# A change to a kernel

A Trainium2 kernel in Tile for eight cores. Each change is traced through the code before it is run; then its result is given, and at the end why.

## The inputs

From the reference program:

~~~python
kernel_name = 'mk_conv_attn_hybrid_d2_conv_nchw384_r4_2e5aeb'
~~~

The reference program's inputs, by name, type and shape, before any split over the cores:

~~~text
x: bfloat16 [32, 96, 32, 32]
L0_conv_qkv_w: bfloat16 [96, 288]
L0_conv_proj_w: bfloat16 [96, 96]
L0_conv_proj_b: bfloat16 [96]
L0_conv_ln_g: bfloat16 [96]
L0_conv_ln_b: bfloat16 [96]
L0_conv_fc1_w: bfloat16 [96, 384]
L0_conv_fc1_b: bfloat16 [384]
L0_conv_fc2_w: bfloat16 [384, 96]
L0_conv_fc2_b: bfloat16 [96]
L1_attn_Wk: bfloat16 [96, 96]
L1_attn_Wq: bfloat16 [96, 96]
L1_attn_Wv: bfloat16 [96, 96]
L1_attn_Wp: bfloat16 [96, 96]
L1_attn_bp: bfloat16 [96]
L1_ffn_W1: bfloat16 [384, 96]
L1_ffn_b1: bfloat16 [384]
L1_ffn_W2: bfloat16 [96, 384]
L1_ffn_b2: bfloat16 [96]
~~~

## The kernel

This version passes the check below. Parts that the changes do not touch are left out, as marked.

~~~python
import math
import concourse.bass as bass
from concourse import mybir
from concourse.masks import make_identity
AF = mybir.ActivationFunctionType
ALU = mybir.AluOpType
AX = mybir.AxisListType
BF = mybir.dt.bfloat16
F32 = mybir.dt.float32
ET = mybir.EngineType
C = 96
L = 1024
NW = 4
G8 = [list(range(8))]
# ... lines 15 to 17 left out
def blocks(nc, t, bs, val, dtype_fill=0.0):
    n = t.shape[1] // bs
    nc.gpsimd.memset(t, val)
    v = t.rearrange("p (n b) -> p n b", b=bs)
    nc.gpsimd.affine_select(out=v, in_=v, pattern=[[-bs, n], [0, bs]], compare_op=ALU.is_ge, fill=0.0, base=0, channel_multiplier=1)
    nc.gpsimd.affine_select(out=v, in_=v, pattern=[[bs, n], [0, bs]], compare_op=ALU.is_ge, fill=0.0, base=bs - 1, channel_multiplier=-1)
def bins():
    return [
        [(0, 0, 512)],
        [(0, 512, 512)],
        [(1, 128, 512)],
        [(2, 256, 512)],
        [(1, 640, 384), (3, 384, 128)],
        [(2, 768, 256), (6, 768, 256)],
        [(3, 512, 512)],
        [(4, 512, 512)],
        [(5, 640, 384), (7, 896, 128)],
    ]
def kernel(tc, ins, outs):
    nc = tc.nc
    out = outs[0]
    pid = nc.sync.partition_id()
    with (
        tc.sbuf_pool(name="cst", bufs=1) as cst,
        tc.sbuf_pool(name="wk", bufs=2) as wk,
        tc.sbuf_pool(name="w1", bufs=1) as w1,
        tc.sbuf_pool(name="sm", bufs=3) as sm,
        tc.sbuf_pool(name="pt", bufs=6) as ptp,
# ... lines 46 to 52 stand in the diff
class Kern:
    def __init__(self, tc, nc, ins, out, pid, cst, wk, w1, sm, ptp, mp, sp, opp):
        self.__dict__.update(locals())
        self.S = {}
    def mtile(self, shape, dt=F32):
        t = self.mp.tile([128, 512] if dt == F32 else [128, 1024], dt, name="mps", tag="m")
        return t
    def consts0(self):
        nc, cst, ins = self.nc, self.cst, self.ins
        self.x = []
        xv = ins["x"].rearrange("b c h w -> b c (h w)")
        for w in range(NW):
            t = cst.tile([C, L], BF, name=f"x{w}")
            self.x.append(t)
        nc.sync.dma_start(self.x[0][:], xv[bass.ds(self.pid, 1)].rearrange("b c f -> (b c) f"))
        def load(name, shape, src, eng=nc.sync):
            t = cst.tile(shape, BF, name=name)
            eng.dma_start(t[:], src)
            return t
        self.qkvw = load("qkvw", [C, 288], ins["L0_conv_qkv_w"][:, :])
        self.fc1w = load("fc1w", [C, 384], ins["L0_conv_fc1_w"][:, :], nc.gpsimd)
# ... lines 74 to 80 stand in the diff
        for w in range(1, NW):
            nc.sync.dma_start(self.x[w][:], xv[bass.ds(self.pid + 8 * w, 1)].rearrange("b c f -> (b c) f"))
        wqkv = cst.tile([C, 3, C], BF, name="wqkv")
        for i, n in enumerate(["L1_attn_Wq", "L1_attn_Wk", "L1_attn_Wv"]):
            nc.sync.dma_start(wqkv[:, i, :], ins[n][:, :])
        self.wqkv = wqkv
        self.wp = load("wp", [C, C], ins["L1_attn_Wp"][:, :])
        self.w1r = load("w1r", [76, 5, C], ins["L1_ffn_W1"][0:380, :].rearrange("(g r) c -> r g c", g=5))
        self.w2r = load("w2r", [C, 384], ins["L1_ffn_W2"][:, :])
# ... lines 90 to 96 stand in the diff
        blocks(nc, self.gnm[:], 3, 1.0 / 3)
        self.hm = cst.tile([C, C], F32, name="hm")
        blocks(nc, self.hm[:], 12, 2.0 / math.pi)
        self.onec = cst.tile([128, 1], BF, name="onec")
        nc.vector.memset(self.onec[:], 1.0)
        self.cen = cst.tile([C, C], F32, name="cen")
        nc.gpsimd.memset(self.cen[:], -1.0 / C)
        nc.gpsimd.affine_select(out=self.cen[:], in_=self.cen[:], pattern=[[-1, C]], compare_op=ALU.not_equal, fill=1.0 - 1.0 / C, base=0, channel_multiplier=1)
    def consts1(self):
# ... lines 106 to 112 stand in the diff
        p = self.mtile(None)
        nc.tensor.matmul(p[:C, 0:384], self.cen[:], fc1g[:], start=True, stop=True)
        self.fc1c = cst.tile([C, 384], BF, name="fc1c")
        V.tensor_copy(self.fc1c[:], p[:C, 0:384])
        p = self.mtile(None)
        for k in range(3):
            nc.tensor.matmul(p[:, k : k + 1], self.fc1w[:, 128 * k : 128 * k + 128], self.vecs[:, 1:2], start=True, stop=True, skip_group_check=True)
        nc.tensor.matmul(p[:C, 4:5], self.projw[:], self.vecs[:, 2:3], start=True, stop=True, skip_group_check=True)
        self.fb = cst.tile([128, 4], F32, name="fb")
        V.tensor_tensor(self.fb[:, 0:3], p[:, 0:3], self.fc1b[:], ALU.add)
        self.b0 = cst.tile([C, 1], F32, name="b0")
        V.tensor_tensor(self.b0[:], p[:C, 4:5], vf[:, 3:4], ALU.add)
        p = self.mtile(None, BF)
# ... lines 126 to 128 left out
        p = self.mtile(None, BF)
# ... lines 130 to 133 left out
        p = self.mtile(None)
        for k in range(3):
            nc.tensor.matmul(p[:, C * k : C * k + C], f2T[:, 128 * k : 128 * k + 128], self.projw[:], start=True, stop=True, skip_group_check=True)
        self.w2p = cst.tile([128, 3, C], BF, name="w2p")
        V.tensor_copy(self.w2p[:].rearrange("p a b -> p (a b)"), p[:, 0:288])
    def consts2(self):
        nc, cst = self.nc, self.cst
        V = nc.vector
        wf = cst.tile([C, 288], F32, name="wf")
        V.tensor_copy(wf[:], self.wqkv[:].rearrange("p a b -> p (a b)"))
        p = self.mtile(None)
        nc.tensor.matmul(p[:C, 0:288], self.cen[:], wf[:], start=True, stop=True)
        self.wpad = cst.tile([C, 2, 2, 6, 32], BF, name="wpad")
        nc.gpsimd.memset(self.wpad[:].rearrange("p a b c d -> p (a b c d)"), 0.0)
        for a in range(2):
            for r in range(2):
# ... lines 150 to 163 stand in the diff
            nc.gpsimd.memset(t[:].rearrange("p a b -> p (a b)"), 1.0)
            self.vp.append(t)
    def consts3(self):
        nc, cst = self.nc, self.cst
        V = nc.vector
        self.identf = cst.tile([128, 128], F32, name="identf")
        V.tensor_copy(self.identf[:], self.ident[:])
        rs = cst.tile([76, 5], F32, name="rs")
        V.tensor_reduce(rs[:], self.w1r[:], AX.X, ALU.add)
        o76 = cst.tile([76, 76], F32, name="o76")
        nc.gpsimd.memset(o76[:], -1.0 / (76 * 96))
        p = self.mtile(None)
# ... lines 176 to 179 left out
        for g in range(5):
            nc.scalar.activation(s1[:, g, :], self.w1r[:, g, :], AF.Sign, bias=nm[:, g : g + 1])
        cm = cst.tile([76, 5], F32, name="cm")
        V.tensor_reduce(cm[:], s1[:], AX.X, ALU.add)
        V.tensor_scalar(cm[:], cm[:], 1.0 / C, None, ALU.mult)
        s1c = cst.tile([76, 5, C], BF, name="s1c")
        V.tensor_tensor(s1c[:], s1[:], cm[:].unsqueeze(2).broadcast_to([76, 5, C]), ALU.subtract)
        p = self.mtile(None, BF)
        for g in range(5):
            nc.tensor.transpose(p[:C, 76 * g : 76 * g + 76], s1c[:, g, :], self.ident[:76, :76])
        V.tensor_copy(self.w1c[0:C, 0:380], p[:C, 0:380])
        yield
        rs2 = cst.tile([C, 1], F32, name="rs2")
        V.tensor_reduce(rs2[:], self.w2r[:], AX.X, ALU.add)
        b19 = cst.tile([C, C], F32, name="b19")
        nc.gpsimd.memset(b19[:, 95:96], 0.0)
        blocks(nc, b19[:, 0:95], 19, -1.0 / (19 * 384))
        p = self.mtile(None)
        nc.tensor.matmul(p[:C, 0:1], b19[:], rs2[:], start=True, stop=True)
        nm2 = cst.tile([C, 1], F32, name="nm2")
        V.tensor_copy(nm2[:], p[:C, 0:1])
        s2 = cst.tile([C, 384], BF, name="s2")
        nc.scalar.activation(s2[:], self.w2r[:], AF.Sign, bias=nm2[:])
        self.w2t = cst.tile([128, 3, C], BF, name="w2t")
        p = self.mtile(None, BF)
        for k in range(3):
            nc.tensor.transpose(p[:, C * k : C * k + C], s2[:, 128 * k : 128 * k + 128], self.ident[:C, :C])
# ... lines 207 to 214 stand in the diff
        for w in range(NW):
            t = cst.tile([97, L], BF, name=f"tn2_{w}")
            nc.gpsimd.memset(t[96:97, :], 1.0)
            self.tn2.append(t)
        gm = cst.tile([32, 32], F32, name="gm")
        nc.gpsimd.memset(gm[:, 30:32], 0.0)
        blocks(nc, gm[:, 0:30], 6, 1.0)
        gd = nc.dram_tensor("gmask_d", [32, 32], F32)
        nc.sync.dma_start(gd[:, :], gm[:])
        self.gmask = cst.tile([128, 4, 32], F32, name="gmask")
        gv = gd[:, :].rearrange("(w c) n -> c w n", c=8)
        nc.sync.dma_start(self.gmask[:], gv[bass.ds(self.pid, 1)].broadcast_to([128, 4, 32]))
        self.valid = cst.tile([128, 4], F32, name="valid")
        V.tensor_reduce(self.valid[:], self.gmask[:], AX.X, ALU.max)
        self.G = []
        for i in range(2):
            t = cst.tile([1, 32], F32, name=f"G{i}")
# ... lines 232 to 267 stand in the diff
        V = nc.vector
        x = self.x[w]
        st = sm.tile([C, 2, 6], F32, name="gst", tag="gst")
        for n in range(2):
            V.bn_stats(st[:, n, :], x[:, 512 * n : 512 * n + 512])
        mv = sm.tile([C, 2], F32, name="gmv", tag="gmv")
        V.bn_aggr(mv[:], st[:].rearrange("p a b -> p (a b)"))
        V.scalar_tensor_tensor(mv[:, 1:2], mv[:, 0:1], mv[:, 0:1], mv[:, 1:2], ALU.mult, ALU.add)
        yield
        p = self.mtile(None)
        nc.tensor.matmul(p[:C, 0:2], self.gnm[:], mv[:], start=True, stop=True)
        g = sm.tile([C, 2], F32, name="gg", tag="gg")
        V.tensor_copy(g[:], p[:C, 0:2])
        nv = sm.tile([C, 1], F32, name="gnv", tag="gnv")
        V.scalar_tensor_tensor(nv[:], g[:, 0:1], g[:, 0:1], g[:, 1:2], ALU.mult, ALU.subtract)
        V.tensor_scalar(nv[:], nv[:], -1.0, 0.0, ALU.mult, ALU.max)
        V.tensor_scalar(nv[:], nv[:], 1e-5, None, ALU.add)
        yield
        lv = sm.tile([C, 1], F32, name="glv", tag="glv")
        nc.scalar.activation(lv[:], nv[:], AF.Ln)
        r = sm.tile([C, 1], F32, name="gr", tag="gr")
        nc.scalar.activation(r[:], lv[:], AF.Exp, scale=-0.5)
        xs = self.wk.tile([C, L], BF, name="xs", tag="xs")
        V.tensor_scalar(xs[:], x[:], g[:, 0:1], r[:], ALU.subtract, ALU.mult)
        self.S["xs", w] = xs
        yield
# ... lines 294 to 316 stand in the diff
        yield
        ln = sm.tile([128, 8, 16], F32, name="nln", tag="nln")
        nc.scalar.activation(ln[:], n2[:], AF.Ln)
        qn = sm.tile([128, 8, 8], F32, name="qn", tag="qn")
        rk = sm.tile([128, 8, 8], F32, name="rk", tag="rk")
        nc.scalar.activation(rk[:], ln[:, :, 8:16], AF.Exp, scale=-0.5)
        nc.scalar.activation(qn[:], ln[:, :, 0:8], AF.Exp, scale=0.5)
        yield
        kn = self.w1.tile([128, 8, C], BF, name="kn", tag="kn")
        vq = self.w1.tile([128, 8, C], BF, name="vq", tag="vq")
        def bc(t):
            return t[:].unsqueeze(3).broadcast_to([128, 8, 8, 12])
        for t, src, r in ((kn, qkv[:, :, 96:192], rk), (vq, qkv[:, :, 192:288], qn)):
            for i in range(0, 8, 4):
                P.tensor_tensor(
                    t[:, i : i + 4, :].rearrange("p t (h d) -> p (t h) d", d=12),
                    src[:, i : i + 4, :].rearrange("p t (h d) -> p t h d", d=12),
                    r[:, i : i + 4, :].unsqueeze(3).broadcast_to([128, 4, 8, 12]),
                    ALU.mult,
                )
        yield
        p = self.mtile(None)
        for i in range(8):
            nc.tensor.matmul(p[:C, 0:C], kn[:, i, :], qkv[:, i, 192:288], start=(i == 0), stop=(i == 7))
        abd = sm.tile([C, C], BF, name="abd", tag="abd")
        V.tensor_tensor(abd[:], p[:C, 0:C], self.hm[:], ALU.mult)
        p = self.mtile(None)
        nc.tensor.matmul(p[:C, 0:C], self.wqT[:], abd[:], start=True, stop=True)
        M = sm.tile([C, C], BF, name="Mq", tag="Mq")
        V.tensor_copy(M[:], p[:C, 0:C])
        yield
        o = self.w1.tile([128, 8, C], BF, name="o0", tag="o0")
        osq = self.w1.tile([128, 8, C], BF, name="osq", tag="osq")
        on2 = sm.tile([128, 8, 8], F32, name="on2", tag="on2")
        for n in range(2):
            p = self.mtile(None)
            for i in range(4):
                j = 4 * n + i
                nc.tensor.matmul(p[:, C * i : C * i + C], xs[:, 128 * j : 128 * j + 128], M[:], start=True, stop=True, skip_group_check=True)
            sl = slice(4 * n, 4 * n + 4)
            V.tensor_tensor(o[:, sl, :], p[:, 0:384].rearrange("p (a b) -> p a b", b=C), vq[:, sl, :], ALU.add)
            P.tensor_tensor(osq[:, sl, :], o[:, sl, :], o[:, sl, :], ALU.mult)
            V.tensor_reduce(on2[:, sl, :], osq[:, sl, :].rearrange("p t (h d) -> p (t h) d", d=12), AX.X, ALU.add)
            yield
        ln2 = sm.tile([128, 8, 8], F32, name="oln", tag="oln")
        nc.scalar.activation(ln2[:], on2[:], AF.Ln)
        ro = sm.tile([128, 8, 8], F32, name="ro", tag="ro")
        nc.scalar.activation(ro[:], ln2[:], AF.Exp, scale=-0.5)
        oh = self.w1.tile([128, 8, C], BF, name="oh", tag="oh")
        yield
        for i in range(0, 8, 4):
            P.tensor_tensor(
                oh[:, i : i + 4, :].rearrange("p t (h d) -> p (t h) d", d=12),
                o[:, i : i + 4, :].rearrange("p t (h d) -> p t h d", d=12),
                ro[:, i : i + 4, :].unsqueeze(3).broadcast_to([128, 4, 8, 12]),
                ALU.mult,
            )
        yield
        p = self.mtile(None, BF)
        for i in range(8):
            nc.tensor.transpose(p[:C, 128 * i : 128 * i + 128], oh[:, i, :], self.ident[:])
# ... lines 378 to 394 stand in the diff
    def l0b(self, w):
        nc = self.nc
        V = nc.vector
        hs, oT = self.S["hs", w], self.S["oT", w]
        x1 = self.cst.tile([C, L], BF, name=f"x1_{w}")
        for n in range(2):
            sl = slice(512 * n, 512 * n + 512)
            p = self.mtile(None)
            nc.tensor.matmul(p[:C, :], self.projw[:], oT[:, sl], start=True, stop=False)
            for k in range(3):
                nc.tensor.matmul(p[:C, :], self.w2p[:, k, :], hs[:, k, sl], start=False, stop=(k == 2))
            V.scalar_tensor_tensor(x1[:, sl], p[:C, :], self.b0[:], self.x[w][:, sl], ALU.add, ALU.add)
            yield
        self.S["x1", w] = x1
    def pre(self, w):
        nc, wk = self.nc, self.wk
# ... lines 411 to 418 stand in the diff
            for i in range(4):
                j = 4 * n + i
                nc.tensor.matmul(p[:, C * i : C * i + C], tn[:, 128 * j : 128 * j + 128], self.wv[:], start=True, stop=True, skip_group_check=True)
            V.tensor_copy(vt[:, 4 * n : 4 * n + 4, :], p[:, 0:384].rearrange("p (a b) -> p a b", b=C))
            yield
        vd = nc.dram_tensor(f"vd{w}", [6144, 16], BF)
        nc.sync.dma_start(vd[:, :].rearrange("(i p j) d -> p i (j d)", p=128, j=6), vt[:])
        vp = self.vp[w % 2]
        nc.sync.dma_start(vp[:, :, 0:16], vd[:, :].rearrange("(b p) d -> p b d", p=128))
        yield
        res = []
        for a in range(2):
            dst = wk.tile([C, L], BF, name="qk%d" % a, tag="qk%d" % a)
            for n in range(2):
                p = self.mtile(None)
                first = [True] * 3
                for j in range(6):
                    for r in range(2):
                        for g in range(3):
                            h = 2 * g + r
                            lo, hi = 1024 * h + 512 * n, 1024 * h + 512 * n + 512
                            t0 = -((j - lo) // 6)
                            t1 = -((j - hi) // 6)
                            p0 = 6 * t0 + j - lo
                            cnt = t1 - t0
                            nc.tensor.matmul(
                                p[32 * g : 32 * g + 32, p0 : p0 + 6 * (cnt - 1) + 1 : 6],
                                self.wpad[:, a, r, j, :],
                                tn[:, t0:t1],
                                start=first[g],
                                stop=(j == 5 and r == 1),
                                skip_group_check=True,
                            )
                            first[g] = False
# ... lines 453 to 544 stand in the diff
        nc.sync.dma_start(ot[:], od[:, :].rearrange("(i p j) d -> p i (j d)", p=128, j=6))
        for _ in range(4):
            yield
        p = self.mtile(None, BF)
        for i in range(8):
            nc.tensor.transpose(p[:C, 128 * i : 128 * i + 128], ot[:, i, :], self.ident[:])
        oT = wk.tile([C, L], BF, name="oT1", tag="oT")
        V.tensor_copy(oT[:], p[:C, :])
        yield
        t2 = self.cst.tile([C, L], BF, name=f"t2_{w}")
        for n in range(2):
            sl = slice(512 * n, 512 * n + 512)
            p = self.mtile(None)
            nc.tensor.matmul(p[:C, :], self.wp[:], oT[:, sl], start=True, stop=True)
            V.scalar_tensor_tensor(t2[:, sl], p[:C, :], self.vf[:, 4:5], self.S["x1", w][:, sl], ALU.add, ALU.add)
            yield
        self.S["t2", w] = t2
    def exch(self, mx, parts, which, w):
        nc, sm, tc = self.nc, self.sm, self.tc
        V = nc.vector
        p = self.mtile(None)
        nc.tensor.transpose(p[0:1, 0:parts], mx[0:parts, 0:1], self.identf[0:parts, 0:parts])
        m = self.cst.tile([1, 1], F32, name=f"xm{which}{w}")
        V.tensor_reduce(m[:], p[0:1, 0:parts], AX.X, ALU.max)
        g = self.cst.tile([1, 8], F32, name=f"xg{which}{w}")
        with tc.collective(replica_groups=G8, shared_outs=[g[:]], sems=1) as cc:
            (recv,) = cc.sems
            inc = cc.remote_dma_broadcast_einops(g[:], m[:], remote_sem=recv, repeat="R p f -> S p (R f)")
            cc.wait_inc(recv, inc, acquire=[g[:]])
        self.S["g", which, w] = g
    def gamma(self, which, w):
        nc, sm = self.nc, self.sm
        V = nc.vector
        lo, hi = {0: (0, 1), 1: (0, 2), 2: (1, 2), 3: (3, 3)}[w]
        G = self.G[which]
        for v in range(lo, hi + 1):
            if ("cp", which, v) not in self.S:
                V.tensor_copy(G[:, 8 * v : 8 * v + 8], self.S["g", which, v][:])
                self.S["cp", which, v] = 1
        n = 8 * (hi - lo + 1)
        p = self.mtile(None)
        nc.tensor.matmul(p[:, 0:n], self.ones_f[:], G[:, 8 * lo : 8 * hi + 8], start=True, stop=True)
        t = sm.tile([128, 32], F32, name="gt", tag="gt")
        V.tensor_tensor(t[:, 0:n], p[:, 0:n], self.gmask[:, w, 8 * lo : 8 * hi + 8], ALU.mult)
        g = sm.tile([128, 4], F32, name="gk", tag="gk")
        V.tensor_reduce(g[:, 0:1], t[:, 0:n], AX.X, ALU.max)
        V.tensor_scalar(g[:, 1:2], g[:, 0:1], 1e-5, None, ALU.add)
        V.tensor_scalar(g[:, 0:1], g[:, 0:1], 1e-30, None, ALU.max)
        V.reciprocal(g[:, 2:4], g[:, 0:2])
        V.tensor_scalar(g[:, 2:3], g[:, 2:3], 128.0 - 1e-5, None, ALU.mult)
        V.tensor_scalar(g[:, 3:4], g[:, 3:4], 128.0, None, ALU.mult)
        k = self.cst.tile([128, 1], F32, name=f"k{which}{w}")
        V.tensor_tensor(k[:], g[:, 2:3], g[:, 3:4], ALU.min)
        V.tensor_tensor(k[:], k[:], self.valid[:, w : w + 1], ALU.mult)
        return k
    def ffa(self, w):
        nc, sm = self.nc, self.sm
# ... lines 602 to 609 stand in the diff
                p = self.mtile(None)
                nc.tensor.matmul(p[:], self.w1c[:, 128 * k : 128 * k + 128], tn2[:, 512 * n : 512 * n + 512], start=True, stop=True)
                V.tensor_reduce(mx[:, 2 * k + n : 2 * k + n + 1], p[:], AX.X, ALU.max, apply_absolute_value=True)
            yield
        V.tensor_reduce(mx[:, 6:7], mx[:, 0:6], AX.X, ALU.max)
        self.exch(mx[:, 6:7], 128, 0, w)
        yield
    def ffg(self, w):
        nc = self.nc
# ... lines 619 to 628 stand in the diff
        V = nc.vector
        h = self.S["h", w]
        y = self.cst.tile([C, L], F32, name=f"y{w}")
        mx = sm.tile([128, 8], F32, name="mx2", tag="mx")
        for n in range(2):
# ... lines 634 to 643 stand in the diff
        self.S["y", w] = y
        yield
    def ffc(self, w):
        nc, tc = self.nc, self.tc
        V = nc.vector
        k2 = self.gamma(1, w)
        yield
        fin = self.wk.tile([C, L], BF, name="fin", tag="fin")
        V.scalar_tensor_tensor(fin[:], self.S["y", w][:], k2[:C, :], self.S["t2", w][:], ALU.mult, ALU.add)
        yield
        every = self.w1.tile([C, 8, L], BF, name="every", tag="every")
        with tc.collective(replica_groups=G8, shared_outs=[every[:]], sems=1) as cc:
            (recv,) = cc.sems
            inc = cc.remote_dma_broadcast_einops(every[:], fin[:], remote_sem=recv, repeat="R p f -> S p R f")
            cc.wait_inc(recv, inc, acquire=[every[:]])
        nc.sync.dma_start(self.out[8 * w : 8 * w + 8].rearrange("b c h w -> c b (h w)"), every[:])
        yield
    def one(self, f, *a):
        f(*a)
        yield
# ... lines 664 to 709 stand in the diff
~~~

## The check

Each version is built for the chip and then run in the instruction-level simulator with its race detector on. The run must end, and the outputs must be finite and agree with the reference within bounds. A version can fail by a data race, a semaphore race, a deadlock, NaN or inf, wrong values, a read of memory that it has not written, or a refusal by the build. The simulator fills memory that was never written with NaN and refuses most reads of bytes that still belong to an earlier tile. Tile gives a tile its slot at its first write; tiles of one tag take their slots in the order in which the code first writes them, while other ready work may be reordered; a deadlock over slots is found when the kernel is built.

## Change 1, to the kernel above

~~~diff
--- before.py
+++ after.py
@@ -46,7 +46,7 @@
         tc.psum_pool(name="mp", bufs=3) as mp,
         tc.psum_pool(name="sp", bufs=2) as sp,
         tc.psum_pool(name="op", bufs=1) as opp,
-        tc.manual_schedule(engines={ET.Activation}),
+        tc.manual_schedule(engines={ET.Activation, ET.PE, ET.DVE, ET.Pool}),
     ):
         K = Kern(tc, nc, ins, out, pid, cst, wk, w1, sm, ptp, mp, sp, opp)
         K.build()
@@ -74,7 +74,7 @@
         self.fc2w = load("fc2w", [128, 3, C], ins["L0_conv_fc2_w"].rearrange("(k p) c -> p k c", p=128), nc.gpsimd)
         self.projw = load("projw", [C, C], ins["L0_conv_proj_w"][:, :], nc.gpsimd)
         vecs = cst.tile([C, 8], BF, name="vecs")
-        for i, n in enumerate(["L0_conv_ln_g", "L0_conv_ln_b", "L0_conv_fc2_b", "L0_conv_proj_b", "L1_attn_bp"]):
+        for i, n in enumerate(["L0_conv_ln_g", "L0_conv_ln_b", "L0_conv_fc2_b", "L0_conv_proj_b", "L1_attn_bp", "L1_ffn_b2"]):
             nc.gpsimd.dma_start(vecs[:, i : i + 1], ins[n].rearrange("(c o) -> c o", o=1))
         self.fc1b = load("fc1b", [128, 3], ins["L0_conv_fc1_b"].rearrange("(k p) -> p k", p=128), nc.gpsimd)
         self.vecs = vecs
@@ -90,7 +90,6 @@
         self.w1c = cst.tile([97, 384], BF, name="w1c")
         nc.vector.memset(self.w1c[:], 0.0)
         nc.sync.dma_start(self.w1c[96:97, :], ins["L1_ffn_b1"].rearrange("(o n) -> o n", o=1))
-        self.b2row = load("b2row", [1, C], ins["L1_ffn_b2"].rearrange("(o n) -> o n", o=1))
         self.ident = cst.tile([128, 128], BF, name="ident")
         make_identity(nc, self.ident[:])
         self.gnm = cst.tile([C, C], F32, name="gnm")
@@ -106,7 +105,7 @@
         nc, cst = self.nc, self.cst
         V = nc.vector
         vf = cst.tile([C, 8], F32, name="vf")
-        V.tensor_copy(vf[:, 0:5], self.vecs[:, 0:5])
+        V.tensor_copy(vf[:, 0:6], self.vecs[:, 0:6])
         self.vf = vf
         fc1g = cst.tile([C, 384], F32, name="fc1g")
         V.tensor_scalar(fc1g[:], self.fc1w[:], vf[:, 0:1], None, ALU.mult)
@@ -150,14 +149,10 @@
                 V.tensor_copy(self.wpad[:, a, r, :, 16 * r : 16 * r + 16], p[:C, 96 * a : 96 * a + 96].rearrange("p (j d) -> p j d", d=16))
         self.wv = cst.tile([C, C], BF, name="wv")
         V.tensor_copy(self.wv[:], p[:C, 192:288])
-        self.par = cst.tile([C, 2], F32, name="par")
         pm = cst.tile([C, C], F32, name="pm")
-        nc.gpsimd.memset(pm[:], 1.0)
-        v = pm[:].rearrange("p (n b) -> p n b", b=32)
-        nc.gpsimd.affine_select(out=v, in_=v, pattern=[[-32, 3], [0, 32]], compare_op=ALU.is_ge, fill=0.0, base=0, channel_multiplier=1)
-        nc.gpsimd.affine_select(out=v, in_=v, pattern=[[32, 3], [0, 32]], compare_op=ALU.is_ge, fill=0.0, base=15, channel_multiplier=-1)
-        V.tensor_reduce(self.par[:, 0:1], pm[:], AX.X, ALU.max)
-        V.tensor_scalar(self.par[:, 1:2], self.par[:, 0:1], -1.0, 1.0, ALU.mult, ALU.add)
+        blocks(nc, pm[:], 16, 1.0)
+        self.hsel = cst.tile([C, 6], F32, name="hsel")
+        V.tensor_reduce(self.hsel[:], pm[:].rearrange("p (h d) -> p h d", d=16), AX.X, ALU.max)
         self.vp = []
         for i in range(2):
             t = cst.tile([128, 48, 17], BF, name=f"vp{i}")
@@ -207,8 +202,6 @@
         V.tensor_copy(self.w2t[:].rearrange("p a b -> p (a b)"), p[:, 0:288])
         nc.vector.memset(self.w2t[:, :, 95:96], 0.0)
         yield
-        self.ones_bf = cst.tile([1, 512], BF, name="ones_bf")
-        V.memset(self.ones_bf[:], 1.0)
         self.ones_f = cst.tile([1, 128], F32, name="ones_f")
         V.memset(self.ones_f[:], 1.0)
         self.tn2 = []
@@ -232,36 +225,51 @@
             V.memset(t[:], 0.0)
             self.G.append(t)
         yield
-    def lnstats(self, src, eps, tag, sq_eng):
+    def lnstats(self, src, eps, dst, mode):
         nc, sm, wk = self.nc, self.sm, self.wk
         V = nc.vector
         sq = wk.tile([C, L], BF, name="lnsq", tag="lnsq")
-        sq_eng.tensor_tensor(sq[:], src[:], src[:], ALU.mult)
+        eng = V if mode == 0 else nc.gpsimd
+        for n in range(2):
+            sl = slice(512 * n, 512 * n + 512)
+            eng.tensor_tensor(sq[:, sl], src[:, sl], src[:, sl], ALU.mult)
+        yield
+        if mode:
+            yield
         p = self.mtile(None)
         for i in range(8):
             nc.tensor.matmul(p[:, i : i + 1], src[:, 128 * i : 128 * i + 128], self.onec[:C, :], start=True, stop=True, skip_group_check=True)
         for i in range(8):
             nc.tensor.matmul(p[:, 8 + i : 9 + i], sq[:, 128 * i : 128 * i + 128], self.onec[:C, :], start=True, stop=True, skip_group_check=True)
-        yield
         m = sm.tile([128, 16], F32, name="lnm", tag="lnm")
         V.tensor_scalar(m[:], p[:, 0:16], 1.0 / C, None, ALU.mult)
-        mm = sm.tile([128, 8], F32, name="lnmm", tag="lnmm")
-        V.tensor_tensor(mm[:], m[:, 0:8], m[:, 0:8], ALU.mult)
         var = sm.tile([128, 8], F32, name="lnv", tag="lnv")
-        V.tensor_tensor(var[:], m[:, 8:16], mm[:], ALU.subtract)
+        V.tensor_tensor(var[:], m[:, 0:8], m[:, 0:8], ALU.mult)
+        V.tensor_tensor(var[:], m[:, 8:16], var[:], ALU.subtract)
         V.tensor_scalar(var[:], var[:], 0.0, eps, ALU.max, ALU.add)
         yield
         lv = sm.tile([128, 8], F32, name="lnl", tag="lnl")
         nc.scalar.activation(lv[:], var[:], AF.Ln)
         r = sm.tile([128, 8], BF, name="lnr", tag="lnr")
         nc.scalar.activation(r[:], lv[:], AF.Exp, scale=-0.5)
+        if mode:
+            self.nd = getattr(self, "nd", 0) + 1
+            rd = nc.dram_tensor(f"rstd{self.nd}", [1, L], BF)
+            nc.sync.dma_start(rd[:, :].rearrange("o (i p) -> p (o i)", p=128), r[:])
+            bc = wk.tile([C, L], BF, name="lnbc", tag="lnbc")
+            nc.sync.dma_start(bc[:], rd[:, :].broadcast_to([C, L]))
+            for _ in range(4):
+                yield
+            V.tensor_tensor(dst[0:C, :], src[:], bc[:], ALU.mult)
+            yield
+            return
         yield
         for n in range(2):
             p = self.mtile(None)
             for i in range(4):
                 j = 4 * n + i
                 nc.tensor.matmul(p[:C, 128 * i : 128 * i + 128], r[:, j : j + 1].broadcast_to([128, C]), self.ident[:], start=True, stop=True, skip_group_check=True)
-            V.tensor_tensor(self.lnout[0:C, 512 * n : 512 * n + 512], src[:, 512 * n : 512 * n + 512], p[:C, :], ALU.mult)
+            V.tensor_tensor(dst[0:C, 512 * n : 512 * n + 512], src[:, 512 * n : 512 * n + 512], p[:C, :], ALU.mult)
             yield
     def gn(self, w):
         nc, sm = self.nc, self.sm
@@ -294,23 +302,18 @@
     def l0a(self, w):
         nc, sm, wk = self.nc, self.sm, self.wk
         V, P = nc.vector, nc.gpsimd
-        yield from self.gn(w)
         xs = self.S["xs", w]
-        qkv = wk.tile([128, 8, 288], BF, name="qkv", tag="qkv")
+        qkv = self.w1.tile([128, 8, 288], BF, name="qkv", tag="qkv")
         for i in range(8):
             p = self.mtile(None)
             nc.tensor.matmul(p[:, 0:288], xs[:, 128 * i : 128 * i + 128], self.qkvw[:], start=True, stop=True)
             V.tensor_copy(qkv[:, i, :], p[:, 0:288])
             if i % 2:
                 yield
-        xr = wk.tile([C, L], BF, name="xr", tag="xr")
-        self.lnout = xr
-        gen = self.lnstats(xs, 1e-5, "a", P)
         sq = self.w1.tile([128, 8, 192], BF, name="sqk", tag="sqk")
         for h in range(2):
             P.tensor_tensor(sq[:, 4 * h : 4 * h + 4, :], qkv[:, 4 * h : 4 * h + 4, 0:192], qkv[:, 4 * h : 4 * h + 4, 0:192], ALU.mult)
         yield
-        yield from gen
         n2 = sm.tile([128, 8, 16], F32, name="n2", tag="n2")
         for h in range(2):
             V.tensor_reduce(n2[:, 4 * h : 4 * h + 4, :], sq[:, 4 * h : 4 * h + 4, :].rearrange("p t (h d) -> p (t h) d", d=12), AX.X, ALU.add)
@@ -378,17 +381,17 @@
         oT = wk.tile([C, L], BF, name="oT", tag="oT")
         V.tensor_copy(oT[:], p[:C, :])
         self.S["oT", w] = oT
-        self.S["xr", w] = xr
         yield
     def silu(self, w):
         nc = self.nc
         hs = self.wk.tile([128, 3, L], BF, name="hs", tag="hs")
         xr = self.S["xr", w]
         for k in range(3):
-            p = self.sp.tile([128, 2, 512], F32, name="S", tag="S")
             for n in range(2):
-                nc.tensor.matmul(p[:, n, :], self.fc1c[:, 128 * k : 128 * k + 128], xr[:, 512 * n : 512 * n + 512], start=True, stop=True)
-            nc.scalar.activation(hs[:, k, :].rearrange("p (n f) -> p n f", n=2), p[:], AF.Silu, bias=self.fb[:, k : k + 1])
+                sl = slice(512 * n, 512 * n + 512)
+                p = self.mtile(None)
+                nc.tensor.matmul(p[:], self.fc1c[:, 128 * k : 128 * k + 128], xr[:, sl], start=True, stop=True)
+                nc.scalar.activation(hs[:, k, sl], p[:], AF.Silu, bias=self.fb[:, k : k + 1])
         self.S["hs", w] = hs
     def expset(self):
         self.nc.scalar.preload_act_table_set(EXPSET)
@@ -411,8 +414,7 @@
         V, P = nc.vector, nc.gpsimd
         x1 = self.S["x1", w]
         tn = wk.tile([C, L], BF, name="tn", tag="tn")
-        self.lnout = tn
-        yield from self.lnstats(x1, 1e-5, "b", P)
+        yield from self.lnstats(x1, 1e-5, tn, 0 if w == 0 else 1)
         vt = wk.tile([128, 8, C], BF, name="vt", tag="vt")
         for n in range(2):
             p = self.mtile(None)
@@ -453,92 +455,88 @@
                 V.tensor_copy(dst[:, 512 * n : 512 * n + 512], p[:C, :])
                 yield
             res.append(dst)
-        ks = []
-        for r in range(2):
-            kt = wk.tile([C, L], BF, name="km%d" % r, tag="km%d" % r)
-            V.tensor_scalar(kt[:], res[1][:], self.par[:, r : r + 1], None, ALU.mult)
-            ks.append(kt)
-        self.S["q", w], self.S["k", w], self.S["vp", w] = res[0], ks, vp
-        yield
-    def attn(self, w):
+        yield
+        km = wk.tile([C, 6, L], BF, name="km", tag="km")
+        for h in range(6):
+            V.tensor_scalar(km[:, h, :], res[1][:], self.hsel[:, h : h + 1], None, ALU.mult)
+            if h % 2:
+                yield
+        self.S["q", w], self.S["k", w], self.S["vp", w] = res[0], km, vp
+        yield
+    def bin_list(self):
+        rows = bins()
+        return [(w, pair, bi, row) for w in range(NW) for pair in ((0, 1), (2, 3), (4, 5)) for bi, row in enumerate(rows)]
+    def qk(self, job):
         nc = self.nc
-        V, P = nc.vector, nc.gpsimd
-        q, ks, vp = self.S["q", w], self.S["k", w], self.S["vp", w]
-        op = self.wk.tile([128, 48, 16], BF, name="opos", tag="opos")
-        scale = C**-0.5
-        pend = None
-        def pv(job):
-            pair, row, pt, ot, last = job
+        w, pair, bi, row = job
+        q, ks = self.S["q", w], self.S["k", w]
+        s = self.sp.tile([128, 2, 512], F32, name="S", tag="S")
+        for hh, h in enumerate(pair):
+            off = 0
+            for kb, t0, wd in row:
+                nc.tensor.matmul(
+                    s[:, hh, off : off + wd],
+                    ks[:, h, 128 * kb : 128 * kb + 128],
+                    q[:, t0 : t0 + wd],
+                    start=True,
+                    stop=True,
+                    skip_group_check=True,
+                )
+                off += wd
+        return s
+    def ex(self, job, s):
+        nc = self.nc
+        w, pair, bi, row = job
+        pt = self.ptp.tile([128, 2, 512], BF, name="pt", tag="pt")
+        nc.scalar.activation(pt[:], s[:], AF.Exp, scale=C**-0.5)
+        off = 0
+        for kb, t0, wd in row:
+            if t0 == 128 * kb:
+                d = pt[:, :, off : off + 128]
+                nc.gpsimd.affine_select(out=d, in_=d, pattern=[[0, 2], [1, 128]], compare_op=ALU.is_ge, fill=0.0, base=0, channel_multiplier=-1)
+            off += wd
+        return pt
+    def pv(self, job, pt):
+        nc = self.nc
+        V = nc.vector
+        w, pair, bi, row = job
+        vp = self.S["vp", w]
+        first = bi == 0
+        if first:
+            self.ot = self.opp.tile([128, 512], F32, name="ot", tag="ot")
+            if pair[0] == 0:
+                self.S["op", w] = self.wk.tile([128, 48, 16], BF, name="opos", tag="opos")
+        ot, op = self.ot, self.S["op", w]
+        lst = []
+        off = 0
+        for kb, t0, wd in row:
+            for c in range(wd // 128):
+                lst.append((t0 // 128 + c == kb, kb, t0 // 128 + c, off + 128 * c))
+            off += wd
+        lst.sort()
+        for dg, kb, qb, o in lst:
             for hh, h in enumerate(pair):
-                off = 0
-                lst = []
-                for kb, t0, wd in row:
-                    for c in range(wd // 128):
-                        lst.append((t0 // 128 + c == kb, kb, t0 // 128 + c, off + 128 * c))
-                    off += wd
-                lst.sort()
-                for dg, kb, qb, o in lst:
-                    s = 8 * hh + qb
-                    nc.tensor.matmul(
-                        ot[:, 17 * s : 17 * s + 17],
-                        pt[:, hh, o : o + 128],
-                        vp[:, 8 * h + kb, :],
-                        start=self.ofirst,
-                        stop=True,
-                        skip_group_check=True,
-                    )
-                    self.ofirst = False
-            if last:
-                ov = ot[:, 0:272].rearrange("p (a b) -> p a b", b=17)
-                rc = self.sm.tile([128, 16], F32, name="rc", tag="rc")
-                V.reciprocal(rc[:], ov[:, :, 16])
-                for hh, h in enumerate(pair):
-                    V.tensor_tensor(
-                        op[:, 8 * h : 8 * h + 8, :],
-                        ov[:, 8 * hh : 8 * hh + 8, 0:16],
-                        rc[:, 8 * hh : 8 * hh + 8].unsqueeze(2).broadcast_to([128, 8, 16]),
-                        ALU.mult,
-                    )
-        bl = bins()
-        for pair in ((0, 2), (4, 1), (3, 5)):
-            ot = None
-            for bi, row in enumerate(bl):
-                s = self.sp.tile([128, 2, 512], F32, name="S", tag="S")
-                off = 0
-                for kb, t0, wd in row:
-                    for hh, h in enumerate(pair):
-                        g = h // 2
-                        nc.tensor.matmul(
-                            s[:, hh, off : off + wd],
-                            ks[h % 2][32 * g : 32 * g + 32, 128 * kb : 128 * kb + 128],
-                            q[32 * g : 32 * g + 32, t0 : t0 + wd],
-                            start=True,
-                            stop=True,
-                            skip_group_check=True,
-                        )
-                    off += wd
-                pt = self.ptp.tile([128, 2, 512], BF, name="pt", tag="pt")
-                nc.scalar.activation(pt[:], s[:], AF.Exp, scale=scale)
-                off = 0
-                for kb, t0, wd in row:
-                    if t0 == 128 * kb:
-                        d = pt[:, :, off : off + 128]
-                        P.affine_select(out=d, in_=d, pattern=[[0, 2], [1, 128]], compare_op=ALU.is_ge, fill=0.0, base=0, channel_multiplier=-1)
-                    off += wd
-                if bi == 0:
-                    ot = self.opp.tile([128, 512], F32, name="ot", tag="ot")
-                if pend is not None:
-                    if pend[4] is False and pend[1] is bl[0]:
-                        self.ofirst = True
-                    pv(pend)
-                pend = (pair, row, pt, ot, bi == len(bl) - 1)
-                yield
-        pv(pend)
-        self.S["op", w] = op
-        yield
+                s = 8 * hh + qb
+                nc.tensor.matmul(
+                    ot[:, 17 * s : 17 * s + 17],
+                    pt[:, hh, o : o + 128],
+                    vp[:, 8 * h + kb, :],
+                    start=first,
+                    stop=True,
+                    skip_group_check=True,
+                )
+                first = False
+        if bi == 8:
+            ov = ot[:, 0:272].rearrange("p (a b) -> p a b", b=17)
+            rc = self.sm.tile([128, 16], F32, name="rc", tag="rc")
+            V.reciprocal(rc[:], ov[:, :, 16])
+            h = pair[0]
+            V.tensor_tensor(op[:, 8 * h : 8 * h + 16, :], ov[:, :, 0:16], rc[:].unsqueeze(2).broadcast_to([128, 16, 16]), ALU.mult)
     def post(self, w):
         nc, wk = self.nc, self.wk
         V = nc.vector
+        for _ in range(3 if w < 3 else 0):
+            yield
         od = nc.dram_tensor(f"od{w}", [6144, 16], BF)
         nc.sync.dma_start(od[:, :].rearrange("(b p) d -> p b d", p=128), self.S["op", w][:])
         ot = wk.tile([128, 8, C], BF, name="otok", tag="otok")
@@ -602,8 +600,7 @@
         V, P = nc.vector, nc.gpsimd
         t2 = self.S["t2", w]
         tn2 = self.tn2[w]
-        self.lnout = tn2
-        yield from self.lnstats(t2, 1e-5, "c", P)
+        yield from self.lnstats(t2, 1e-5, tn2, 0 if w == 3 else 1)
         mx = sm.tile([128, 8], F32, name="mx", tag="mx")
         for k in range(3):
             for n in range(2):
@@ -619,10 +616,11 @@
         k1 = self.gamma(0, w)
         h = self.wk.tile([128, 3, L], BF, name="hf", tag="hs")
         for k in range(3):
-            p = self.sp.tile([128, 2, 512], F32, name="S", tag="S")
             for n in range(2):
-                nc.tensor.matmul(p[:, n, :], self.w1c[:, 128 * k : 128 * k + 128], self.tn2[w][:, 512 * n : 512 * n + 512], start=True, stop=True)
-            nc.scalar.activation(h[:, k, :].rearrange("p (n f) -> p n f", n=2), p[:], AF.Gelu, scale=k1[:])
+                sl = slice(512 * n, 512 * n + 512)
+                p = self.mtile(None)
+                nc.tensor.matmul(p[:], self.w1c[:, 128 * k : 128 * k + 128], self.tn2[w][:, sl], start=True, stop=True)
+                nc.scalar.activation(h[:, k, sl], p[:], AF.Gelu, scale=k1[:])
         self.S["h", w] = h
     def ffb(self, w):
         nc, sm = self.nc, self.sm
@@ -634,10 +632,9 @@
             sl = slice(512 * n, 512 * n + 512)
             p = self.mtile(None)
             for k in range(3):
-                nc.tensor.matmul(p[:C, :], self.w2t[:, k, :], h[:, k, sl], start=(k == 0), stop=False)
-            nc.tensor.matmul(p[:C, :], self.b2row[:], self.ones_bf[:], start=False, stop=True)
-            V.tensor_reduce(mx[:C, n : n + 1], p[:C, :], AX.X, ALU.max, apply_absolute_value=True)
-            nc.scalar.copy(y[:, sl], p[:C, :])
+                nc.tensor.matmul(p[:C, :], self.w2t[:, k, :], h[:, k, sl], start=(k == 0), stop=(k == 2))
+            nc.scalar.activation(y[:, sl], p[:C, :], AF.Identity, bias=self.vf[:, 5:6])
+            V.tensor_reduce(mx[:C, n : n + 1], y[:, sl], AX.X, ALU.max, apply_absolute_value=True)
             yield
         V.tensor_reduce(mx[:C, 2:3], mx[:C, 0:2], AX.X, ALU.max)
         self.exch(mx[:, 2:3], C, 1, w)
@@ -664,46 +661,83 @@
     def seq(self, *gens):
         for g in gens:
             yield from g
-    def interleave(self, main, side, rate):
-        acc = 0.0
-        done = False
-        for _ in main:
-            acc += rate
-            while acc >= 1 and not done:
-                acc -= 1
+    def rr(self, *gens):
+        gens = [g for g in gens]
+        while gens:
+            for g in list(gens):
                 try:
-                    next(side)
+                    yield next(g)
                 except StopIteration:
-                    done = True
-        for _ in side:
-            pass
+                    gens.remove(g)
     def run(self, g):
         for _ in g:
             pass
+    def l0(self, w, *cluster):
+        def mlp():
+            xr = self.wk.tile([C, L], BF, name="xr", tag="xr")
+            self.S["xr", w] = xr
+            yield from self.lnstats(self.S["xs", w], 1e-5, xr, 0 if w == 0 else 1)
+        return self.seq(
+            self.gn(w),
+            self.rr(self.l0a(w), mlp()),
+            self.one(self.cluster, w, *cluster),
+            self.l0b(w),
+            self.one(self.consts2) if w == 0 else iter(()),
+            self.pre(w),
+        )
+    def cluster(self, w, *ffg):
+        for f in ffg:
+            self.ffg(f)
+        if w is not None:
+            self.silu(w)
+        self.expset()
     def build(self):
+        one, seq, rr = self.one, self.seq, self.rr
         self.expset()
         self.consts0()
         self.consts1()
-        self.run(self.l0a(0))
-        self.silu(0)
-        self.expset()
-        self.run(self.l0b(0))
-        self.consts2()
-        self.run(self.pre(0))
-        c3 = self.consts3()
-        one, seq = self.one, self.seq
-        def l0rest(w, *cluster):
-            return seq(self.l0a(w), *cluster, one(self.silu, w), one(self.expset), self.l0b(w), self.pre(w))
-        self.interleave(self.attn(0), seq(c3, l0rest(1)), 1.5)
-        self.interleave(self.attn(1), seq(self.post(0), self.ffa(0), l0rest(2)), 2.0)
-        self.interleave(
-            self.attn(2),
-            seq(self.post(1), self.ffa(1), self.l0a(3), one(self.silu, 3), one(self.ffg, 0), one(self.expset), self.l0b(3), self.pre(3), self.ffb(0)),
-            2.2,
-        )
-        self.interleave(
-            self.attn(3),
-            seq(self.post(2), self.ffa(2), one(self.ffg, 1), one(self.ffg, 2), one(self.expset), self.ffb(1), self.ffc(0), self.ffb(2), self.ffc(1)),
-            1.6,
-        )
+        self.run(self.l0(0))
+        jobs = self.bin_list()
+        sides = {
+            0: (lambda: rr(self.consts3(), self.l0(1)), 51),
+            1: (lambda: rr(seq(self.post(0), self.ffa(0)), self.l0(2)), 67),
+            2: (lambda: rr(seq(self.post(1), self.ffa(1)), seq(self.l0(3, 0), self.ffb(0))), 70),
+            3: (lambda: seq(self.post(2), self.ffa(2), one(self.cluster, None, 1, 2), rr(seq(self.ffb(1), self.ffc(0)), seq(self.ffb(2), self.ffc(1)))), 40),
+        }
+        s_next = self.qk(jobs[0])
+        prev = None
+        side, rate, acc = None, 0, 0.0
+        self.cnt = 0
+        def step(amount):
+            nonlocal acc, side
+            acc += amount
+            while acc >= 1:
+                acc -= 1
+                if side is not None:
+                    try:
+                        next(side)
+                        self.cnt += 1
+                    except StopIteration:
+                        side = None
+        for i, job in enumerate(jobs):
+            w = job[0]
+            if i % 27 == 0:
+                mk, n = sides[w]
+                side, rate, acc = mk(), n / 25.0, 0.0
+                self.cnt = 0
+            s = s_next
+            if i % 27 == 26 and side is not None:
+                for _ in side:
+                    self.cnt += 1
+                print("LEFT wave", w, self.cnt)
+                side = None
+            if i + 1 < len(jobs):
+                s_next = self.qk(jobs[i + 1])
+            step(rate / 2)
+            pt = self.ex(job, s)
+            step(rate / 2)
+            if prev is not None:
+                self.pv(*prev)
+            prev = (job, pt)
+        self.pv(*prev)
         self.run(seq(self.post(3), self.ffa(3), self.ffc(2), one(self.ffg, 3), self.ffb(3), self.ffc(3)))
~~~

### Trace

1. Hunks in order.
 - `manual_schedule` gains PE, DVE and Pool.
 - `vecs`/`vf` gain column 5 (`L1_ffn_b2`), and `b2row`, `ones_bf` and `par` go.
 - `hsel` [96,6] replaces `par`.
 - `lnstats` takes `dst` and `mode`. Mode 1 adds DRAM `rstd{n}` and tag `lnbc`.
 - `l0a` loses `gn` and its layer norm, and `qkv` moves to the one-slot pool.
 - `silu` and `ffg` use tag `m` instead of `S`.
 - `pre` writes `km` [96,6,1024].
 - `attn` splits into `qk`, `ex` and `pv` with new head pairs, and `post` waits three yields.
 - `ffb` adds its bias on ScalarE.
 - `interleave` becomes `rr`, `l0`, `cluster` and a stepped `build`.

2. Does fixed order on four engines close a cycle over the three `m` slots? In this code, where each stretch between yields reads one `m` tile before it takes the next, that needs a generator that yields with a PSUM tile still to be read. The old `lnstats` yielded between its matmuls and the read of `p`. The new one goes straight to `V.tensor_scalar(m[:], p[:, 0:16], ...)`. In `gn`, `l0a`, `l0b`, `pre`, `post`, `ffa`, `ffb`, `exch` and `gamma` each visible `p` gets its last reader before the next yield. Lines 176 to 179 of `consts3` are left out. Each earlier `m` tile is therefore finished in code order before its slot is wanted again.

3. Slots of `S`: `qk(jobs[i+1])` precedes `ex(job i)`. S(i+1) takes the slot of S(i-1), whose `ex` was issued one trip earlier. `ot` has one slot: job 9's first `pv` comes after job 8's `bi == 8` reads. PSUM is 3 + 2×2 + 1 = 8 banks. No cycle.

4. Two-slot tags under `rr`. `lnsq` and `lnbc` can be live in two generators: `ffa` on one side, `mlp` on the other. Inside `l0` the `mlp` part ends before `pre`, so two suffice. `oT` has the `l0a` tile and `oT1`: two. `hs` in `cluster(3, 0)` holds hf(0) and hs(3); hs(2) was last read in wave 1. In wave 3 hf(1) and hf(2) follow `ffb(0)`, which the drain at `i % 27 == 26` has issued. `mx` has three slots for two users. All close.

5. Are the dictionary reads written in time? `post(0)` reads `S["op",0]`, whose last write is in `pv(job 26)`, called at the end of trip 27. Rate 67/25 = 2.68 gives 1 next, then 1 more (0.34 + 1.34 = 1.68), and only one of them goes to `post`. It still has two waits left, so the read comes later. In wave 2 the steps are 1.4 and 1.8, the same count. In wave 3 the rate is 1.6, one next in trip 81. `post(3)` follows the last `pv`. Closed.

6. `qk(jobs[27])` is called in trip 26 after the `for _ in side` drain, so q, k and vp of window 1 exist.

7. `ffg(0)` in `cluster(3, 0)` calls `gamma(0, 0)`, which covers windows 0 to 1 and needs `S["g",0,1]`. That comes from `ffa(1)` in the same `rr`. Left branch: `post(1)` yields 3+4+1+2 = 10 times, `lnstats` mode 1 yields 2+1+4+1 = 8, and the maxima yield 3, so `exch` runs in the 22nd next. Right branch: `gn` yields 3, `l0a` 4+1+1+1+1+1+2+1+1+1 = 14, `mlp` 8, so the cluster runs in the 26th next. The outer `rr` alternates one to one, hence `exch` is four rounds ahead.

8. Wave 3: `cluster(None, 1, 2)` follows `ffa(2)`. `ffb(1)` and `ffb(2)` each run `exch` in their third next, while `ffc(0)` and `ffc(1)` start in the fourth. `gamma(1, 1)` needs windows 0, 1 and 2 and has them. At the tail `ffa(3)` precedes `ffg(3)`, and `ffb(3)` precedes `ffc(3)`.

9. Mode 1 broadcast. `r[p, i]` is token 128i+p, since the matmul takes columns 128i on. `rd` viewed `"o (i p) -> p (o i)"` puts it at 128i+p, and `broadcast_to([C, L])` reads it back per token. The Trainium skill's DMA page says that queue order does not order a dependent DMA; the completion wait must come from Tile's tracking of the DRAM tensor, as `vd` and `od` need for their write and reread. Names are unique through `self.nd`. Strided two-byte elements are slow, and the page calls them a descriptor each: 1024 elements over 16 engines, far below 65,535.

10. `dst` is now an argument, so two live `lnstats` cannot swap targets as a shared `self.lnout` would let them.

11. `hsel`: `blocks(nc, pm[:], 16, 1.0)` sets pm[p, c] where p//16 == c//16. The reduce over d gives hsel[p, h] = (p//16 == h). In `pre`, head h = 2g+r lands at partitions 32g+16r = 16h. So `km[:, h, :]` keeps only that head, and K = 96 contraction with all of q is the head's score. Right.

12. `pv`: slot s = 8·hh+qb, and `op[:, 8 * h : 8 * h + 16, :]` with h = `pair[0]` covers heads h and h+1. The pairs are now adjacent, so this fits. `start=first` is true for only the first matmul into the bank. The PSUM page says that the clear covers the bank's bits, after which each 17-column group overwrites and then adds. `bi == 8` is the ninth row.

13. `ffb`: `vf[:, 5:6]` comes from `vecs` column 5, loaded by the widened list and copied by `vf[:, 0:6]`. ScalarE writes y, DVE then reduces y; Tile orders the pair. ScalarE reading PSUM with a [96,1] bias is legal.

14. `vp[w % 2]`: `pre(2)` rewrites `vp[0]` late in wave 1, after `pv(job 26)`. `qk0` and `km` of window w+2 take the slots of window w after its last `qk`.

15. Space in bytes per partition.
 - `wk`: eight 4096-byte tags 32768 + `fin` 4096 + `hs` 12288 + `vt` 3072 + `km` 24576 + `opos` 3072 + `otok` 3072 = 82944.
 - `w1`: 4608 + 3072 + 7680 + 16384 = 31744.
 - `pt`: 12288. `sm`: about 3×3328 = 9984.
 - `cst`: x, x1, t2, tn2 4×8192, y 16384, the remainder about 24200, so about 73400.
 - Total about 210360 against about 208 KiB. It fits by about 2.5 KB; a few left-out small tiles are estimated here.

16. Collectives: every core runs the same order and each `exch` sends before it waits, so a blocked engine waits only on sends earlier in the peers' order. The landing tiles `xg` are private per use; `every` is a declared shared output, as before.

17. Forecast: no fault found. The riskiest new access is the `rstd` DRAM round trip under a fixed order, closed by tracked DRAM dependencies and the matching index 128i+p. Remaining doubt lies in the narrow SBUF margin and in the unseen collective details.

Verdict before the run: it passes the check (chance of passing: 75 in 100).

### Result

The version passed the check.

## Why change 1 passed

A near version read memory that it had not written, or went out of bounds:

~~~text
concourse.bass_interp.WorkerFailure: Worker process crashed during simulation: 1 (exit code 1), 2 (exit code 1), 3 (exit code 1), 4 (exit code 1), 5 (exit code 1), 6 (exit code 1), 7 (exit code 1), 8 (exit code 1)
Worker 1 raised RuntimeError: Attempt to read data for sbuf tensor opos_723 (id: 101) accessed memory that's partially uninitialized
(The other workers' errors are in this exception's `raised`, and on stderr.)
~~~

From that version to this one:

~~~diff
--- before.py
+++ after.py
@@ -536,4 +536,6 @@
         nc, wk = self.nc, self.wk
         V = nc.vector
+        for _ in range(3 if w < 3 else 0):
+            yield
         od = nc.dram_tensor(f"od{w}", [6144, 16], BF)
         nc.sync.dma_start(od[:, :].rearrange("(b p) d -> p b d", p=128), self.S["op", w][:])
~~~

The easiest place to break was the read of `self.S["op", w]` in `post`. The last job of a window is not consumed in its own trip: `build` calls `self.pv(*prev)` at the end of the next trip, after both `step(rate / 2)` calls. In trip 27, when window 1 starts, `sides[1]` runs at 67/25 = 2.68, so each half step adds 1.34. The first next goes into `seq(self.post(0), self.ffa(0))`, the second into `self.l0(2)`. Only then does `pv(job 26)` run, whose `bi == 8` branch writes the last pair's 16 rows of `opos`, `op[:, 8 * h : 8 * h + 16, :]` with h = 4.

Tile takes dependencies from code order, so a read written before that write gets no wait for it. Without the loop, the first next into `post` traces the store of all 48 rows to `od`, while rows 32 to 47 have no writer yet. That matches "opos_723 ... partially uninitialized"; the message does not name the window, and window 0 is likely.

`for _ in range(3 if w < 3 else 0): yield` makes the first next stop before the store. Window 3 needs no delay, because the final `self.pv(*prev)` precedes `post(3)`. The rule comes from the code and the message.

On a chip. No chip run of this version is shown, and a pass in the simulator leaves that open.

The trace in hindsight. The forecast was right. Step 5 decided it: it counted the nexts of trip 27 and found `post` still short of its store when the last `pv` is called. Its "two waits left" is right: one yield spent of three. Two statements are false. Step 5 says "In wave 2 the steps are 1.4 and 1.8, the same count"; 70/25 = 2.8, and the accumulator reads 1.4, then 0.4 + 1.4 = 1.8, so the values are accumulator readings, each step adding 1.4; the count of two holds. Step 16 says that each `exch` "sends before it waits"; `cc.wait_inc` here only declares the count and holds no engine, and the core's later reads and writes of the buffer in `acquire=` wait for it, such as the copy of `self.S["g", which, v]` in `gamma`. For those accesses its conclusion holds, because they come later in code order than the sends. The pass settles the SBUF doubt of step 15, which rested on estimates; step 2 left lines 176 to 179 open.

To carry over. When a software-pipelined loop consumes its last job one trip late, count in code order how many generator steps run before that consumer, and check that nothing reading its output is traced among them.
